# A change to a kernel

A Trainium2 kernel in raw Bass. Each change is traced through the code before it is run; then its result is given, and at the end why.

## The inputs

The reference program's inputs, by name, type and shape:

~~~text
x: float32 [32, 64, 256]
ctx_1024: float32 [32, 1601, 256]
L0_xattn_Wq: float32 [256, 256]
L0_xattn_bq: float32 [256]
L0_xattn_Wk: float32 [256, 256]
L0_xattn_bk: float32 [256]
L0_xattn_Wv: float32 [256, 256]
L0_xattn_bv: float32 [256]
L0_xattn_Wo: float32 [256, 256]
L0_xattn_bo: float32 [256]
L0_attn_Wq: float32 [256, 256]
L0_attn_Wk: float32 [256, 256]
L0_attn_Wv: float32 [256, 256]
L0_attn_Wo: float32 [256, 256]
L0_ffn_w_router: float32 [8, 256]
L0_ffn_w_gate: float32 [512, 256]
L0_ffn_w_down: float32 [8, 256, 512]
~~~

## The kernel

This version passes the check below. Parts that the changes do not touch are left out, as marked.

~~~python
from contextlib import ExitStack
import concourse.bass as bass
from concourse import mybir
F32 = mybir.dt.float32
F32R = mybir.dt.float32r
U32 = mybir.dt.uint32
ALU = mybir.AluOpType
ACT = mybir.ActivationFunctionType
AX = mybir.AxisListType
P = 128
B, TQ, C = 32, 64, 256
S = 1601
H, D = 16, 16
KC = C // P
HM = P // D
HB = HM // 2
HR = P // 2
TILES = -(-S // P)
TAIL_ROWS = S - (TILES - 1) * P
GROUP = 4
GROUPS = -(-TILES // GROUP)
SP = S + 1
VW = D + 1
PAIRS = H // 2
BP = B // 2
E, TOPK, HID = 8, 2, 512
CAPACITY = -(-(B * TQ) * 5 // (E * 4))
KH = HID // P
EPS = 1e-5
GATE_EPS = 1e-6
NEG = -1e30
SCALE = D ** -0.5
HALF_SCALE = D ** -0.25
V_USES = -(-TILES // 2)
A_USES = 8 * (GROUPS - 1) + 2
S0, S1, PV, T = ("S0",), ("S1",), ("PV",), ("T",)
D0, D1, D2 = (("D", n) for n in range(3))
def k_(g, m):
    return ("K", g, m)
def v_(u):
    return ("V", u)
def a_(g, j):
    return ("A", g, j)
SLOTS = [
# ... lines 45 to 52 left out
    [S0, a_(2, 3), D0, S1, a_(2, 4), D1, v_(5), PV, a_(2, 5), D2, T],
    [a_(2, 6), S0, S1, D0, k_(3, 0), a_(2, 7), D1, PV, k_(3, 1), D2, T],
    [S0, a_(3, 0), D0, S1, a_(3, 1), D1, v_(6), PV, D2, T],
    [S0, ("M", 0), D0, S1, ("M", 1), D1, PV, ("XT",), D2, T],
    [S0, D0, S1, PV, D1, ("Q",), D2, T],
]
YZ_ORDER = [it for slot in SLOTS for it in slot if it[0] in ("K", "A", "M", "XT", "Q")]
YZ = {it: n % 2 for n, it in enumerate(YZ_ORDER)}
assert len(YZ_ORDER) % 2 == 0
T_PE = ["o_turned", "on_turned", "cross_out", "ln2_turned", "qk", "v", "s0", "s1", "p_turned0",
        "p_turned1", "pv", "at_turned", "self_out", "ln3_turned", "router", "cumsum", "hidden",
        "down0", "down1", "down2", "down3"]
T_DVE = ["xbo", "rden", "on", "x1", "stat2", "aggr2", "eps2", "xn2", "xnT2", "s0", "s1", "smax", "pT0", "ssum", "srec", "at", "x2", "stat3",
         "aggr3", "eps3", "xn3", "xnT3", "lmax", "esum", "erec", "gates", "top8", "topi", "topf",
         "oh0", "oh1", "mask", "keep", "msum", "kept", "gk", "gsum", "geps", "grec", "comb",
         "den", "sig0", "sig1", "sig2", "sig3", "hid", "y0", "y1", "y2", "y3", "y4", "y5", "y6", "y7"]
T_ACT = ["onT0", "onT1", "qkT", "vb0", "vb1", "p", "pT1", "atT", "gexp", "hexp"]
T_POOL = ["rstd2", "kb00", "kb01", "kb10", "kb11", "ssub", "rstd3"]
T_SLOT = {n: k + (k > T_PE.index("s1")) + (k > T_PE.index("cumsum")) + (k > T_PE.index("hidden"))
          for k, n in enumerate(T_PE)}
PUT_OFF = {"xn2": ("cross_out", 1, 0), "p": ("s1", 2, 0), "ssum": ("p_turned0", 1, 0),
           "xn3": ("self_out", 1, 0), "gates": ("router", 1, 0), "sig0": ("hidden", 1, 0),
           "sig1": ("hidden", 1, 1), "sig2": ("hidden", 1, 2), "sig3": ("hidden", 2, 0),
           "hid": ("hidden", 2, 1)}
T_DRAIN = {
    "o_turned": ("dve", "on"), "on_turned": ("act", "onT1"), "cross_out": ("dve", "x1"),
    "ln2_turned": ("dve", "xnT2"), "qk": ("act", "qkT"), "v": ("act", "vb1"), "s0": ("dve", "s0"),
    "s1": ("dve", "s1"), "p_turned0": ("dve", "pT0"), "p_turned1": ("act", "pT1"),
    "pv": ("dve", "at"), "at_turned": ("act", "atT"), "self_out": ("dve", "x2"),
    "ln3_turned": ("dve", "xnT3"), "router": ("act", "gexp"), "cumsum": ("dve", "keep"),
    "hidden": ("dve", "hid"), "down0": ("dve", "y1"), "down1": ("dve", "y3"),
    "down2": ("dve", "y5"), "down3": ("dve", "y7"),
}
def rows_of(t):
    return P if t < TILES - 1 else TAIL_ROWS
def cols_of(g):
    return min(GROUP * P, SP - g * GROUP * P)
def build(nc, a, out):
    with ExitStack() as ctx:
        def sb(name, shape, dt=F32):
            return ctx.enter_context(nc.sbuf_tensor(name, shape, dt))
        def sem(name):
            return ctx.enter_context(nc.semaphore(name))
        ident = sb("ident", [P, P])
        ones = sb("ones", [P, P])
        tri = sb("tri", [P, P])
# ... lines 99 to 122 left out
        q_max = [sb(f"q_max{n}", [HR + 1, KC, 2, HB * TQ], F32R) for n in range(2)]
        v_sb = [sb(f"v_sb{n}", [P, TILES * H * VW + 2 * D]) for n in range(2)]
        probs = [sb(f"probs{n}", [P, H * TQ]) for n in range(2)]
        q_hi, q_lo = sb("q_hi", [P, KC, HB * TQ], F32R), sb("q_lo", [P, KC, HB * TQ], F32R)
# ... lines 127 to 134 left out
        o_sb = sb("o_sb", [P, 4, 2 * TQ])
        x_res = sb("x_res", [P, C])
        x_bo = x_res
        rden = sb("rden", [P, H])
        attended = sb("attended", [P, 2, C])
# ... lines 140 to 147 left out
        k_block = sb("k_block", [P, 2, KC, HB, TQ])
# ... lines 149 to 152 left out
        hexp = flat_block[:, 0:HID].rearrange("p (m t) -> p m t", t=P)
        hidden = flat_block[:, HID:2 * HID].rearrange("p (m t) -> p m t", t=P)
# ... lines 155 to 159 left out
        y_sb = xn
        s_ps = [ctx.enter_context(nc.psum_tensor(f"s_ps{n}", [P, 2, 512], F32)) for n in range(2)]
        o_ps = ctx.enter_context(nc.psum_tensor("o_ps", [P, 512], F32))
        x_ps = ctx.enter_context(nc.psum_tensor("x_ps", [P, 512], F32))
        yz_ps = [ctx.enter_context(nc.psum_tensor(f"yz_ps{n}", [P, 512], F32)) for n in range(2)]
# ... lines 165 to 170 left out
        res_in = sem("res_in")
        out_done = sem("out_done")
# ... lines 173 to 189 left out
        t_pe, t_dve, t_act, t_pool = sem("t_pe"), sem("t_dve"), sem("t_act"), sem("t_pool")
        def apart(eng):
            eng.sem_inc(wait_carrier, 1)
        def tail_wait(eng, who, name, p):
            s, names = {"pe": (t_pe, T_PE), "dve": (t_dve, T_DVE), "act": (t_act, T_ACT),
                        "pool": (t_pool, T_POOL)}[who]
            eng.wait_ge(s, p * len(names) + names.index(name) + 1)
        N_CONST, N_SPLIT, N_WEIGHTS, N_TAIL_WEIGHTS = 14, 7, 7, 8
        MOVES = 6 * 16
        block = ctx.enter_context(nc.Block())
        def run(eng, step, tail_only, begin):
            begin()
            step(eng, -2, 0, None, main=False, prep=False, qprep=True, tail=False)
            step(eng, -1, 1, None, main=False, prep=True, qprep=True, tail=False)
            step(eng, 0, 0, 0, main=True, prep=True, qprep=True, tail=False)
            step(eng, 1, 1, 0, main=True, prep=True, qprep=True, tail=False)
            with eng.Fori(1, BP - 1) as i:
                step(eng, i * 2, 0, i, main=True, prep=True, qprep=True, tail=True)
                step(eng, i * 2 + 1, 1, i, main=True, prep=True, qprep=True, tail=True)
            step(eng, B - 2, 0, BP - 1, main=True, prep=True, qprep=False, tail=True)
            step(eng, B - 1, 1, BP - 1, main=True, prep=False, qprep=False, tail=True)
            tail_only(BP - 1)
        def pieces():
            return [(t, it) for t in range(TILES) for it in SLOTS[t]]
        def tail_of_slot(c, t):
            return [n for n in T_PE if T_SLOT[n] == c * TILES + t]
        def put_off_to(c, t, j):
            return [n for n, (fill, late, k) in PUT_OFF.items()
                    if T_SLOT[fill] + late == c * TILES + t and k == j]
        def put_off_of(fill):
            return [n for n, (f, _, _) in PUT_OFF.items() if f == fill]
        xr = a["x"].rearrange("b t d -> (b t) d")
        outr = out.rearrange("b t d -> (b t) d")
        ctx_t = a["ctx_t"]
        @block.sync
        def _(sp):
            def begin():
                def load(dst, src):
                    sp.dma_start(dst, src).then_inc(weights_in, 16)
                sp.sem_inc(out_done, 16)
                load(wq[:], a["wq"].rearrange("(k p) n -> p k n", p=P))
                load(staged[0], a["wk"].rearrange("(k p) n -> p k n", p=P))
                load(staged[1], a["wv"].rearrange("(k p) n -> p k n", p=P))
                for dst, n in ((bq, "bq"), (bk, "bk"), (bv, "bv")):
                    load(dst[:], a[n])
                load(bo[:], a["bo"].partition_broadcast(P))
            def late_weights():
                for dst, n in ((wo, "wo"), (sq, "sq"), (sk, "sk"), (sv, "sv"), (so, "so"),
                               (w_router, "router"), (w_gate, "gate"), (w_down, "down")):
                    sp.dma_start(dst[:], a[n].rearrange("(k p) n -> p k n", p=P)).then_inc(tail_weights_in, 16)
            def step(sp, b, c, i, main, prep, qprep, tail):
                if qprep:
                    if main or prep:
                        sp.wait_ge(q_filled, b * 2 + 3)
                    sp.dma_start(xq[:], xr[bass.ds(b * TQ + 2 * TQ, TQ), :]).then_inc(xq_in, 16)
                if prep:
                    stack_q(sp, b + 1, 1 - c, main)
                    load_ctx(sp, b + 1, 3)
                    stack_k(sp, b + 1, 0, main)
                if qprep:
                    load_ctx(sp, b + 2, 0)
                if not main and prep:
                    late_weights()
                if prep:
                    stack_k(sp, b + 1, 1, main)
                if qprep:
                    load_ctx(sp, b + 2, 1)
                if tail and c == 1:
                    store(sp, i - 1)
                if main and c == 1:
                    load_res(sp, i)
                if prep:
                    stack_k(sp, b + 1, 2, main)
                if qprep:
                    load_ctx(sp, b + 2, 2)
                if prep:
                    stack_k(sp, b + 1, 3, main)
            def move(sp, dst, src, done):
                sp.dma_start(dst.bitcast(F32), src.bitcast(F32)).then_inc(done, 16)
            def stack_q(sp, b, c, main):
                sp.wait_ge(q_cut_step, b * 4 + 4)
                apart(sp)
                if main and not (isinstance(b, int) and b == 1):
                    sp.wait_ge(scores_ready, b * TILES - TILES)
                for hf in range(2):
                    rows = slice(hf * HR, (hf + 1) * HR)
                    move(sp, q_pair[c][0:HR, :, hf], q_hi[rows], q_in)
                    move(sp, q_pair[c][HR:P, :, hf], q_hi[rows], q_in)
                    move(sp, q_max[c][0:HR, :, hf], q_lo[rows], q_in)
            def stack_k(sp, b, gr, main):
                n = min(GROUP * P, S - gr * GROUP * P)
                cols = slice(gr * GROUP * P, gr * GROUP * P + n)
                sp.wait_ge(k_lo_made, b * 8 + gr * 2 + 2)
                apart(sp)
                if main:
                    sp.wait_ge(scores_ready, b * TILES - TILES + min(GROUP * gr + GROUP, TILES))
                for hf in range(2):
                    rows = slice(hf * HR, (hf + 1) * HR)
                    move(sp, k_pair[0:HR, :, hf, cols], k_hi[gr % 2][rows, :, 0:n], k_in[gr])
                    move(sp, k_pair[HR:P, :, hf, cols], k_lo[gr % 2][rows, :, 0:n], k_in[gr])
                    move(sp, k_one[0:HR, :, hf, cols], k_hi[gr % 2][rows, :, 0:n], k_in[gr])
            def load_ctx(sp, b, gr):
                if not (isinstance(b, int) and b == 0 and gr == 0):
                    sp.wait_ge(ctx_cut, b * GROUPS + gr)
                n = min(GROUP * P, S - gr * GROUP * P)
                sp.dma_start(ctx_raw[:, :, 0:n],
                             ctx_t[bass.ds(b * C, C), gr * GROUP * P:gr * GROUP * P + n]
                             .rearrange("(k p) s -> p k s", p=P)).then_inc(ctx_in, 16)
            def load_res(sp, p):
                sp.dma_start(x_res[:], xr[bass.ds(p * P, P), :]).then_inc(res_in, 16)
            def store(sp, p):
                tail_wait(sp, "dve", "y7", p)
                sp.dma_start(outr[bass.ds(p * P, P), :], y_sb[:]).then_inc(out_done, 16)
            def tail_only(p):
                store(sp, p)
                sp.wait_ge(out_done, 16 * BP + 16)
            staged = [hidden[:].rearrange("p (k x) n -> p k (x n)", k=KC),
                      hexp[:].rearrange("p (k x) n -> p k (x n)", k=KC)]
            run(sp, step, tail_only, begin)
        @block.gpsimd
        def _(pool):
            g = nc.gpsimd
            def begin():
                n = [0]
                def made(ins):
                    n[0] += 1
                    ins.then_inc(consts_ready, 1)
                    pool.wait_ge(consts_ready, n[0])
                made(g.memset(ones[:], 1.0))
                made(g.affine_select(out=ident[:], in_=ones[:], compare_op=ALU.is_equal, fill=0.0, base=0,
                                     pattern=[[-1, P]], channel_multiplier=1))
                made(g.affine_select(out=tri[:], in_=ones[:], compare_op=ALU.is_ge, fill=0.0, base=0,
                                     pattern=[[1, P]], channel_multiplier=-1))
                made(g.affine_select(out=head_mask[:], in_=ones[:, 0:HM], compare_op=ALU.is_ge, fill=0.0,
                                     base=0, pattern=[[-D, HM]], channel_multiplier=1))
                made(g.affine_select(out=head_mask[:], in_=head_mask[:], compare_op=ALU.is_ge, fill=0.0,
                                     base=D - 1, pattern=[[D, HM]], channel_multiplier=-1))
                made(g.tensor_tensor(block_mask[:], head_mask[:, 0:HB], head_mask[:, HB:HM], ALU.add))
                made(g.affine_select(out=half_mask[:], in_=ones[:, 0:2], compare_op=ALU.is_ge, fill=0.0,
                                     base=0, pattern=[[-TQ, 2]], channel_multiplier=1))
                made(g.affine_select(out=half_mask[:], in_=half_mask[:], compare_op=ALU.is_ge, fill=0.0,
                                     base=TQ - 1, pattern=[[TQ, 2]], channel_multiplier=-1))
                made(g.memset(causal[:], 0.0))
                for lo in (0, TQ):
                    made(g.affine_select(out=causal[lo:lo + TQ, :], in_=causal[lo:lo + TQ, :],
                                         compare_op=ALU.is_ge, fill=NEG, base=0, pattern=[[-1, TQ]],
                                         channel_multiplier=1))
                made(g.iota(iota8[:], pattern=[[1, E]], base=0, channel_multiplier=0,
                            allow_small_or_imprecise_dtypes=True))
                made(g.memset(neg_half[:], -0.5))
                made(g.memset(chosen_before[:], 0.0))
            def cut_q(b):
                v = b * 4
                pool.wait_ge(q_drained, b * 2 + 2)
                if not (isinstance(b, int) and b == 0):
                    pool.wait_ge(q_cut_step, v)
                    pool.wait_ge(q_in, b * MOVES)
                    pool.wait_ge(a_filled, b * A_USES)
                apart(pool)
                g.tensor_copy(qT_hi[:], qT[:]).then_inc(q_cut_step, 1)
                pool.wait_ge(q_cut_step, v + 1)
                spread(q_hi, qT_hi[:].bitcast(F32)).then_inc(q_cut_step, 1)
                g.tensor_tensor(qT_lo[:], qT[:], qT_hi[:].bitcast(F32), ALU.subtract).then_inc(q_cut_step, 1)
                pool.wait_ge(q_cut_step, v + 3)
                spread(q_lo, qT_lo[:]).then_inc(q_cut_step, 1)
            def spread(dst, src):
                shape = [P, KC, HB, TQ]
                mask = block_mask[:].unsqueeze(2).unsqueeze(1).to_broadcast(shape)
                return g.tensor_tensor(dst[:].rearrange("p k (h t) -> p k h t", t=TQ),
                                       src.unsqueeze(2).to_broadcast(shape), mask, ALU.mult)
            def cut_ctx(b, c, gr):
                n = cols_of(gr)
                pool.wait_ge(ctx_in, (b * GROUPS + gr + 1) * 16)
                if gr >= 2:
                    pool.wait_ge(v_filled, b * V_USES + 2 * gr - 2)
                elif not (isinstance(b, int) and b == 0):
                    pool.wait_ge(v_filled, b * V_USES - 1 + gr)
                src = ctx_raw[:, :, 0:n]
                hi, lo = ctx_hi[gr % 2][:, :, 0:n], ctx_lo[gr % 2][:, :, 0:n]
                apart(pool)
                g.tensor_copy(hi, src).then_inc(ctx_hi_made, 1)
                pool.wait_ge(ctx_hi_made, b * GROUPS + gr + 1)
                g.tensor_tensor(lo, src, hi.bitcast(F32), ALU.subtract).then_inc(ctx_cut, 1)
            def rstd(s, mv, p):
                g.tensor_tensor(mv[:, 3:4], mv[:, 2:3], neg_half[0:p, :], ALU.pow).then_inc(s, 1)
            def step(pool, b, c, i, main, prep, qprep, tail):
                if prep:
                    cut_q(b + 1)
                for t in range(TILES):
                    if prep and t in (3, 6):
                        cut_ctx(b + 1, 1 - c, t // 3 + 1)
                    if qprep and t in (9, 11):
                        cut_ctx(b + 2, c, (t - 9) // 2)
                    if qprep and t == 10:
                        pool.wait_ge(q_norm_step, b * 4 + 11)
                        rstd(q_rstd, xq_mv, TQ)
                    if tail:
                        for n in tail_of_slot(c, t):
                            tail_part(n, i - 1)
            def tail_part(n, p):
                if n in ("cross_out", "self_out"):
                    k = "2" if n == "cross_out" else "3"
                    tail_wait(pool, "dve", "eps" + k, p)
                    rstd(t_pool, t_mv, P)
                elif n == "qk":
                    tail_wait(pool, "act", "qkT", p)
                    shape = [P, HB, TQ]
                    for bb in range(2):
                        for m in range(KC):
                            src = sqkT[:, 1, m, bb * TQ:(bb + 1) * TQ]
                            g.tensor_tensor(k_block[:, bb, m], src.unsqueeze(1).to_broadcast(shape),
                                            block_mask[:].unsqueeze(2).to_broadcast(shape),
                                            ALU.mult).then_inc(t_pool, 1)
                elif n == "s1":
                    tail_wait(pool, "dve", "smax", p)
                    g.tensor_tensor(s_sb[:], s_sb[:], s_max[:].unsqueeze(2).to_broadcast([P, H, TQ]),
                                    ALU.subtract).then_inc(t_pool, 1)
            def tail_only(p):
                for n in T_PE:
                    tail_part(n, p)
            run(pool, step, tail_only, begin)
        @block.scalar
        def _(act):
            s = nc.scalar
            def begin():
                pass
            def exp_tile(b, c, t):
                par, r = (c + t) % 2, rows_of(t)
                act.wait_ge(scores_ready, b * TILES + t + 1)
                if not (isinstance(b, int) and b == 0 and t < 2):
                    act.wait_ge(pv_done, b * TILES + t - 1)
                s.activation(probs[par][0:r, :], s_ps[par][0:r].rearrange("p a n -> p (a n)"),
                             ACT.Exp).then_inc(probs_ready, 1)
            def k_part(b, gr, m):
                n = cols_of(gr)
                if m == 0:
                    if gr >= 2:
                        act.wait_ge(k_in[gr - 2], b * MOVES + MOVES)
                    elif not (isinstance(b, int) and b == 0):
                        act.wait_ge(k_in[gr + 2], b * MOVES)
                act.wait_ge(k_filled, b * 8 + gr * 2 + m + 1)
                s.activation(k_hi[gr % 2][:, m, 0:n],
                             yz_ps[YZ[("K", gr, m)]][:, 0:n], ACT.Identity,
                             bias=bk[:, m:m + 1]).then_inc(k_hi_made, 1)
            def max_part(b, c, m):
                act.wait_ge(max_turned, b * 2 + m + 1)
                s.activation(q_max[c][HR:HR + 1, m].rearrange("o h n -> o (h n)"),
                             yz_ps[YZ[("M", m)]][HR:HR + 1, :], ACT.Copy).then_inc(max_rows_made, 1)
            def v_part(b, c, u):
                act.wait_ge(v_filled, b * V_USES + u + 1)
                n = 2 if 2 * u + 1 < TILES else 1
                r = rows_of(2 * u)
                dst = v_sb[c][0:r, 2 * u * H * VW:(2 * u + n) * H * VW].rearrange("p (h d) -> p h d", d=VW)
                src = x_ps[0:r, 0:n * C].rearrange("p (h d) -> p h d", d=D)
                s.activation(dst[:, :, 0:D], src, ACT.Copy).then_inc(v_copied, 1)
            def tail_deferred(n, p):
                if n == "p":
                    tail_wait(act, "pool", "ssub", p)
                    s.activation(s_sb[:], s_sb[:], ACT.Exp).then_inc(t_act, 1)
            def tail_part(n, p):
                if n not in ("on_turned", "qk", "v", "p_turned1", "at_turned", "router", "hidden"):
                    return
                tail_wait(act, "pe", n, p)
                if n == "on_turned":
                    for k in range(KC):
                        s.activation(tT[:, k, :], x_ps[:, k * P:(k + 1) * P], ACT.Identity,
                                     bias=bv[:, k:k + 1]).then_inc(t_act, 1)
                elif n == "qk":
                    s.activation(sqkT[:].rearrange("p j k t -> p (j k t)"), x_ps[:], ACT.Copy,
                                 scale=HALF_SCALE).then_inc(t_act, 1)
                elif n == "v":
                    src = x_ps[:].rearrange("p (b q h d) -> p (b q) h d", b=2, q=PAIRS, h=2)
                    for h in range(2):
                        dst = v_block[:].rearrange("p b q h d -> p (b q) h d")
                        s.activation(dst[:, :, h, :], src[:, :, h, :], ACT.Copy,
                                     scale=half_mask[:, h:h + 1]).then_inc(t_act, 1)
                elif n == "p_turned1":
                    s.activation(pT[:, 4:8, :], x_ps[:].rearrange("p (q t) -> p q t", q=4),
                                 ACT.Copy).then_inc(t_act, 1)
                elif n == "at_turned":
                    s.activation(tT[:], x_ps[:, 0:KC * P].rearrange("p (k t) -> p k t", k=KC),
                                 ACT.Copy).then_inc(t_act, 1)
                elif n == "router":
                    tail_wait(act, "dve", "lmax", p)
                    s.activation(gate[:, 0, :], x_ps[:, 0:E], ACT.Exp, bias=gcol[:, 0:1]).then_inc(t_act, 1)
                elif n == "hidden":
                    s.activation(hexp[:].rearrange("p m t -> p (m t)"), x_ps[:], ACT.Exp,
                                 scale=-1.0).then_inc(t_act, 1)
            def step(act, b, c, i, main, prep, qprep, tail):
                if not main and not prep:
                    act.wait_ge(weights_in, 16 * N_WEIGHTS)
                    act.wait_ge(consts_ready, N_CONST)
                for t, it in pieces():
                    if it == S1 and main:
                        exp_tile(b, c, t)
                    elif it[0] == "K" and prep:
                        k_part(b + 1, it[1], it[2])
                    elif it[0] == "M" and prep:
                        max_part(b + 1, 1 - c, it[1])
                    elif it[0] == "V" and prep:
                        if it[1] == 0 and not main:
                            act.wait_ge(split_ready, N_SPLIT)
                        v_part(b + 1, 1 - c, it[1])
                    elif it[0] == "D" and tail:
                        for n in put_off_to(c, t, it[1]):
                            tail_deferred(n, i - 1)
                    elif it == T and tail:
                        for n in tail_of_slot(c, t):
                            tail_part(n, i - 1)
            def tail_only(p):
                for n in T_PE:
                    tail_part(n, p)
                    for d in put_off_of(n):
                        tail_deferred(d, p)
            run(act, step, tail_only, begin)
        @block.vector
        def _(dve):
            v = nc.vector
            def begin():
                n = [0]
                def made(ins):
                    n[0] += 1
                    ins.then_inc(split_ready, 1)
                    dve.wait_ge(split_ready, n[0])
                made(v.memset(v_sb[0][:], 1.0))
                made(v.memset(v_sb[1][:], 1.0))
                dve.wait_ge(consts_ready, N_CONST)
                made(v.memset(k_one[HR:HR + 1].bitcast(F32), 1.0))
                dve.wait_ge(weights_in, 16 * N_WEIGHTS)
                for src, hi, lo in ((hidden, wk_hi, wk_lo), (hexp, wv_hi, wv_lo)):
                    src = src[:].rearrange("p (k x) n -> p k (x n)", k=KC)
                    made(v.tensor_copy(hi[:], src))
                    made(v.tensor_tensor(lo[:], src, hi[:].bitcast(F32), ALU.subtract))
            def k_part(b, gr, m):
                n = cols_of(gr)
                dve.wait_ge(k_hi_made, b * 8 + gr * 2 + m + 1)
                v.scalar_tensor_tensor(out=k_lo[gr % 2][:, m, 0:n], in0=yz_ps[YZ[("K", gr, m)]][:, 0:n],
                                       scalar=bk[:, m:m + 1], in1=k_hi[gr % 2][:, m, 0:n].bitcast(F32),
                                       op0=ALU.add, op1=ALU.subtract).then_inc(k_lo_made, 1)
# ... lines 529 to 541 left out
            def max_part(b):
                dve.wait_ge(a_reduced, b * A_USES + A_USES)
                v.tensor_reduce(neg_max[:], maxima[:].rearrange("p g q -> p q g"), AX.X, ALU.max,
                                negate=True).then_inc(neg_max_made, 1)
            def norm_stats(b):
                dve.wait_ge(xq_in, b * 16 + 16)
                v.bn_stats(xq_stat[:], xq[:]).then_inc(q_norm_step, 1)
                dve.wait_ge(q_norm_step, b * 4 + 1)
                apart(dve)
                v.bn_aggr(xq_mv[:, 0:2], xq_stat[:]).then_inc(q_norm_step, 1)
                dve.wait_ge(q_norm_step, b * 4 + 2)
                v.tensor_scalar(xq_mv[:, 2:3], xq_mv[:, 1:2], EPS, None, ALU.add).then_inc(q_norm_step, 1)
            def norm_apply(b):
                dve.wait_ge(q_rstd, b + 1)
                v.tensor_scalar(xq[:], xq[:], xq_mv[:, 0:1], xq_mv[:, 3:4], ALU.subtract,
                                ALU.mult).then_inc(q_norm_step, 1)
            def xt_part(b):
                dve.wait_ge(q_filled, b * 2 + 1)
                v.tensor_copy(xqT[:].rearrange("p k t -> p (k t)"),
                              yz_ps[YZ[("XT",)]][:, 0:KC * TQ]).then_inc(q_drained, 1)
            def q_part(b):
                dve.wait_ge(q_filled, b * 2 + 2)
                if not (isinstance(b, int) and b == 0):
                    dve.wait_ge(q_cut_step, b * 4)
                for m in range(KC):
                    ins = v.tensor_scalar(qT[:, m, :], yz_ps[YZ[("Q",)]][:, m * TQ:(m + 1) * TQ],
                                          bq[:, m:m + 1], SCALE, ALU.add, ALU.mult)
                ins.then_inc(q_drained, 1)
            def copy_o(b, c, i):
                dve.wait_ge(pv_done, b * TILES + TILES)
                src = o_ps[:, 0:4 * TQ].rearrange("p (g t) -> p g t", g=4)
                v.tensor_copy(o_sb[:, :, c * TQ:(c + 1) * TQ], src).then_inc(o_copied, 1)
            def bcast(ap, shape, axis):
                return ap.unsqueeze(axis).to_broadcast(shape)
            def counted(p):
                def done(ins, name):
                    ins.then_inc(t_dve, 1)
                    tail_wait(dve, "dve", name, p)
                return done
            def tail_deferred(n, p):
                done = counted(p)
                if n in ("xn2", "xn3"):
                    k, x = n[2], (x1 if n == "xn2" else x2)
                    tail_wait(dve, "pool", "rstd" + k, p)
                    done(v.tensor_scalar(xn[:], x[:], t_mv[:, 0:1], t_mv[:, 3:4], ALU.subtract, ALU.mult),
                         "xn" + k)
                elif n == "ssum":
                    tail_wait(dve, "act", "p", p)
                    done(v.tensor_reduce(s_sum[:], s_sb[:], AX.X, ALU.add), "ssum")
                    done(v.reciprocal(s_rec[:], s_sum[:]), "srec")
                elif n == "gates":
                    tail_wait(dve, "act", "gexp", p)
                    done(v.tensor_reduce(gcol[:, 1:2], gate[:, 0, :], AX.X, ALU.add), "esum")
                    done(v.reciprocal(gcol[:, 2:3], gcol[:, 1:2]), "erec")
                    done(v.tensor_scalar(gate[:, 1, :], gate[:, 0, :], gcol[:, 2:3], None, ALU.mult), "gates")
                    apart(dve)
                    done(v.max(gate[:, 2, :], gate[:, 1, :]), "top8")
                    apart(dve)
                    done(v.max_index(top_i[:], gate[:, 2, :], gate[:, 1, :]), "topi")
                    done(v.tensor_copy(gate[:, 3, :], top_i[:]), "topf")
                    for k in range(TOPK):
                        done(v.tensor_scalar(gate[:, 4 + k, :], iota8[:], gate[:, 3, k:k + 1], None,
                                             ALU.is_equal), f"oh{k}")
                    done(v.tensor_tensor(gate[:, 6, :], gate[:, 4, :], gate[:, 5, :], ALU.add), "mask")
                elif n.startswith("sig"):
                    if n == "sig0":
                        tail_wait(dve, "act", "hexp", p)
                        done(v.tensor_scalar(hexp, hexp, 1.0, None, ALU.add), "den")
                    m = int(n[3])
                    done(v.reciprocal(hexp[:, m, :], hexp[:, m, :]), n)
                elif n == "hid":
                    done(v.tensor_tensor(hidden.rearrange("p m t -> p (m t)"), x_ps[:],
                                         hexp.rearrange("p m t -> p (m t)"), ALU.mult), n)
            def tail_part(n, p):
                done = counted(p)
                def norm(x, k):
                    done(v.bn_stats(t_stat[:], x[:]), "stat" + k)
                    apart(dve)
                    done(v.bn_aggr(t_mv[:, 0:2], t_stat[:]), "aggr" + k)
                    done(v.tensor_scalar(t_mv[:, 2:3], t_mv[:, 1:2], EPS, None, ALU.add), "eps" + k)
                if n not in ("on_turned", "qk", "v", "p_turned1", "at_turned", "hidden"):
                    tail_wait(dve, "pe", n, p)
                if n == "o_turned":
                    dve.wait_ge(res_in, p * 16 + 16)
                    done(v.tensor_tensor(x_bo[:], x_res[:], bo[:], ALU.add), "xbo")
                    o = x_ps[:].rearrange("p (h d) -> p h d", d=2 * D)
                    done(v.reciprocal(rden[:].unsqueeze(2), o[:, :, D:D + 1]), "rden")
                    done(v.tensor_tensor(on[:].rearrange("p (h d) -> p h d", d=D), o[:, :, 0:D],
                                         bcast(rden[:], [P, H, D], 2), ALU.mult), "on")
                elif n == "cross_out":
                    done(v.tensor_tensor(x1[:], x_ps[:, 0:C], x_bo[:], ALU.add), "x1")
                    dve.wait_ge(out_done, p * 16 + 16)
                    norm(x1, "2")
                elif n in ("ln2_turned", "ln3_turned"):
                    done(v.tensor_copy(xnT[:].rearrange("p k t -> p (k t)"), x_ps[:, 0:KC * P]),
                         "xnT" + n[2])
                elif n in ("s0", "s1"):
                    m = int(n[1])
                    done(v.tensor_tensor(s_sb[:, m * HM:(m + 1) * HM, :],
                                         x_ps[:].rearrange("p (h t) -> p h t", t=TQ),
                                         bcast(causal[:], [P, HM, TQ], 1), ALU.add), n)
                    if m == 1:
                        done(v.tensor_reduce(s_max[:], s_sb[:], AX.X, ALU.max), "smax")
                elif n == "p_turned0":
                    done(v.tensor_copy(pT[:, 0:4, :], x_ps[:].rearrange("p (q t) -> p q t", q=4)), "pT0")
                elif n == "pv":
                    done(v.tensor_tensor(on[:].rearrange("p (h d) -> p h d", d=D),
                                         x_ps[:, 0:C].rearrange("p (h d) -> p h d", d=D),
                                         bcast(s_rec[:], [P, H, D], 2), ALU.mult), "at")
                elif n == "self_out":
                    done(v.tensor_tensor(x2[:], x_ps[:, 0:C], x1[:], ALU.add), "x2")
                    norm(x2, "3")
                elif n == "router":
                    done(v.tensor_reduce(gcol[:, 0:1], x_ps[:, 0:E], AX.X, ALU.max, negate=True), "lmax")
                elif n == "cumsum":
                    done(v.tensor_scalar(gate[:, 7, :], x_ps[:, 0:E], float(CAPACITY), None, ALU.is_le),
                         "keep")
                    done(v.tensor_tensor(chosen_before[:], chosen_before[:], gate[:, 6, :], ALU.add), "msum")
                    done(v.tensor_tensor(gate[:, 8, :], gate[:, 6, :], gate[:, 7, :], ALU.mult), "kept")
                    done(v.tensor_tensor(gate[:, 9, :], gate[:, 8, :], gate[:, 1, :], ALU.mult), "gk")
                    done(v.tensor_reduce(gcol[:, 3:4], gate[:, 9, :], AX.X, ALU.add), "gsum")
                    done(v.tensor_scalar(gcol[:, 4:5], gcol[:, 3:4], GATE_EPS, None, ALU.add), "geps")
                    done(v.reciprocal(gcol[:, 5:6], gcol[:, 4:5]), "grec")
                    done(v.tensor_scalar(gate[:, 10, :], gate[:, 9, :], gcol[:, 5:6], None, ALU.mult), "comb")
                elif n.startswith("down"):
                    for k in range(2):
                        e = 2 * int(n[4]) + k
                        done(v.scalar_tensor_tensor(out=y_sb[:], in0=x_ps[:, k * C:(k + 1) * C],
                                                    scalar=gate[:, 10, e:e + 1],
                                                    in1=(x2 if e == 0 else y_sb)[:], op0=ALU.mult,
                                                    op1=ALU.add), f"y{e}")
            def step(dve, b, c, i, main, prep, qprep, tail):
                for t, it in pieces():
                    if it[0] == "K" and prep:
                        k_part(b + 1, it[1], it[2])
                    elif it[0] == "A" and prep:
                        a_part(b + 1, 1 - c, it[1], it[2])
                        if it == a_(GROUPS - 1, 1):
                            max_part(b + 1)
                    elif it == PV and qprep and t == 9:
                        norm_stats(b + 2)
                    elif it == PV and qprep and t == 10:
                        norm_apply(b + 2)
                    elif it[0] == "XT" and qprep:
                        xt_part(b + 2)
                    elif it[0] == "Q" and qprep:
                        q_part(b + 2)
                    elif it[0] == "D" and tail:
                        for n in put_off_to(c, t, it[1]):
                            tail_deferred(n, i - 1)
                    elif it == T and tail:
                        for n in tail_of_slot(c, t):
                            tail_part(n, i - 1)
                if main:
                    if c == 0 and not (isinstance(i, int) and i == 0):
                        tail_wait(dve, "pe", "o_turned", i - 1)
                    copy_o(b, c, i)
            def tail_only(p):
                for n in T_PE:
                    tail_part(n, p)
                    for d in put_off_of(n):
                        tail_deferred(d, p)
            run(dve, step, tail_only, begin)
        @block.tensor
        def _(pe):
            mm, tr = nc.tensor.matmul, nc.tensor.transpose
            last_x = [None]
            def x_free():
                if last_x[0] is not None:
                    last_x[0]()
# ... lines 712 to 725 left out
            def three(out_, wt_hi, wt_lo, mv_hi, mv_lo):
                n = 0
                for k in range(KC):
                    for w_, m_ in ((wt_hi, mv_hi), (wt_hi, mv_lo), (wt_lo, mv_hi)):
                        ins = mm(out_, w_[:, k], m_[:, k], start=(n == 0), stop=(n == 3 * KC - 1))
                        n += 1
                return ins
            def full(out_, w_, m_, chunks):
                for k in range(chunks):
                    ins = mm(out_, w_(k), m_(k), start=(k == 0), stop=(k == chunks - 1))
                return ins
            def k_part(b, gr, m):
                n, cols = cols_of(gr), slice(m * P, (m + 1) * P)
                if m == 0:
                    pe.wait_ge(ctx_cut, b * GROUPS + gr + 1)
                ch, cl = ctx_hi[gr % 2][:, :, 0:n], ctx_lo[gr % 2][:, :, 0:n]
                three(yz_ps[YZ[("K", gr, m)]][:, 0:n], wk_hi[:, :, cols], wk_lo[:, :, cols], ch,
                      cl).then_inc(k_filled, 1)
            def v_part(b, u):
                x_free()
                for t in range(2 * u, min(2 * u + 2, TILES)):
                    gr, r = t // GROUP, rows_of(t)
                    cols = slice((t % GROUP) * P, (t % GROUP) * P + r)
                    ins = three(x_ps[0:r, (t % 2) * C:(t % 2 + 1) * C], ctx_hi[gr % 2][:, :, cols],
                                ctx_lo[gr % 2][:, :, cols], wv_hi[:], wv_lo[:])
                ins.then_inc(v_filled, 1)
                last_x[0] = lambda: pe.wait_ge(v_copied, b * V_USES + u + 1)
# ... lines 753 to 767 left out
            def scores(b, c, t, m):
                par, r = (c + t) % 2, rows_of(t)
                if m == 0:
# ... lines 771 to 775 left out
                    if not (isinstance(b, int) and b == 0 and t < 2):
                        pe.wait_ge(probs_ready, b * TILES + t - 1)
                cols = slice(t * P, t * P + r)
                for hf in range(2):
# ... lines 780 to 784 left out
            def pv(b, c, t):
                par, r = (c + t) % 2, rows_of(t)
                pe.wait_ge(probs_ready, b * TILES + t + 1)
                if t == 0:
                    pe.wait_ge(v_copied, b * V_USES + V_USES)
# ... lines 790 to 800 left out
            def max_turn(b, m):
                pe.wait_ge(neg_max_made, b + 1)
                for j in range(4):
                    q = 4 * m + j
                    ins = mm(yz_ps[YZ[("M", m)]][HR:HR + 1, j * P:(j + 1) * P], neg_max[:, q:q + 1],
                             ident[:], start=True, stop=True)
                ins.then_inc(max_turned, 1)
            def xt_part(b):
                pe.wait_ge(q_norm_step, b * 4 + 4)
                apart(pe)
                for k in range(KC):
                    ins = tr(yz_ps[YZ[("XT",)]][:, k * TQ:(k + 1) * TQ], xq[:, k * P:(k + 1) * P],
                             ident[0:TQ, 0:TQ])
                ins.then_inc(q_filled, 1)
            def q_part(b):
                pe.wait_ge(q_drained, b * 2 + 1)
                for m in range(KC):
                    ins = full(yz_ps[YZ[("Q",)]][:, m * TQ:(m + 1) * TQ],
                               lambda k: wq[:, k, m * P:(m + 1) * P], lambda k: xqT[:, k, :], KC)
                ins.then_inc(q_filled, 1)
            def tail_part(n, p):
                def need(who, name):
                    tail_wait(pe, who, name, p)
                x_free()
                if n == "o_turned":
# ... lines 826 to 828 left out
                elif n in ("on_turned", "at_turned", "ln2_turned", "ln3_turned"):
                    need("dve", {"on": "on", "at": "at", "ln2": "xn2", "ln3": "xn3"}[n.split("_")[0]])
                    src = xn if n[0:2] == "ln" else on
                    for k in range(KC):
                        ins = tr(x_ps[:, k * P:(k + 1) * P], src[:, k * P:(k + 1) * P], ident[:])
                elif n in ("cross_out", "self_out"):
                    need("act", "onT1" if n == "cross_out" else "atT")
                    w = wo if n == "cross_out" else so
                    ins = full(x_ps[:, 0:C], lambda k: tT[:, k, :], lambda k: w[:, k, :], KC)
                elif n == "qk":
                    need("dve", "xnT2")
                    for j, w in enumerate((sq, sk)):
                        for m in range(KC):
                            ins = full(x_ps[:, (KC * j + m) * P:(KC * j + m + 1) * P],
                                       lambda k: w[:, k, m * P:(m + 1) * P], lambda k: xnT[:, k, :], KC)
                elif n == "v":
                    for bb in range(2):
                        for half in range(2):
                            ins = full(x_ps[half * TQ:(half + 1) * TQ, bb * C:(bb + 1) * C],
                                       lambda k: xnT[:, k, bb * TQ:(bb + 1) * TQ],
                                       lambda k: sv[:, k, :], KC)
                elif n in ("s0", "s1"):
                    m = int(n[1])
                    need("pool", "kb11")
                    apart(pe)
                    for hf in range(2):
# ... lines 855 to 860 left out
                        if hf == 0:
                            ins.then_inc(first_half_done, 1)
                            pe.wait_ge(first_half_done, p * 2 + m + 1)
                            apart(pe)
                elif n in ("p_turned0", "p_turned1"):
                    need("act", "p")
                    flat = s_sb[:].rearrange("p h t -> p (h t)")
                    for j in range(4):
                        q = 4 * int(n[-1]) + j
                        ins = tr(x_ps[:, j * P:(j + 1) * P], flat[:, q * P:(q + 1) * P], ident[:])
                elif n == "pv":
                    need("act", "pT1")
                    for bb in range(2):
                        for q in range(PAIRS):
                            ins = mm(x_ps[bb * TQ:(bb + 1) * TQ, q * 2 * D:(q + 1) * 2 * D],
                                     pT[:, q, bb * TQ:(bb + 1) * TQ], v_block[:, bb, q].rearrange("p h d -> p (h d)"),
                                     start=True, stop=True)
                elif n == "router":
                    need("dve", "xnT3")
                    ins = full(x_ps[:, 0:E], lambda k: xnT[:, k, :], lambda k: w_router[:, k, :], KC)
                elif n == "cumsum":
                    need("dve", "mask")
                    mm(x_ps[:, 0:E], tri[:], gate[:, 6, :], start=True, stop=False)
                    ins = mm(x_ps[:, 0:E], ones[:], chosen_before[:], start=False, stop=True)
                elif n == "hidden":
                    for m in range(KH):
                        ins = full(x_ps[:, m * P:(m + 1) * P], lambda k: w_gate[:, k, m * P:(m + 1) * P],
                                   lambda k: xnT[:, k, :], KC)
                elif n.startswith("down"):
                    need("dve", "hid")
                    j = int(n[4])
                    ins = full(x_ps[:], lambda k: hidden[:, k, :],
                               lambda k: w_down[:, k, j * 512:(j + 1) * 512], KH)
                ins.then_inc(t_pe, 1)
                last_x[0] = lambda: tail_wait(pe, *T_DRAIN[n], p)
            def begin():
                pe.wait_ge(consts_ready, N_CONST)
                pe.wait_ge(split_ready, N_SPLIT)
                pe.wait_ge(weights_in, 16 * N_WEIGHTS)
            def step(pe, b, c, i, main, prep, qprep, tail):
                if main and c == 0:
                    last_x[0] = lambda: pe.wait_ge(v_copied, b * V_USES + V_USES)
                    if isinstance(b, int) and b == 0:
                        pe.wait_ge(tail_weights_in, 16 * N_TAIL_WEIGHTS)
                for t, it in pieces():
                    if it in (S0, S1) and main:
                        scores(b, c, t, (S0, S1).index(it))
                    elif it[0] == "V" and prep:
                        v_part(b + 1, it[1])
                    elif it[0] == "K" and prep:
                        yz_free(it, b)
                        k_part(b + 1, it[1], it[2])
                    elif it[0] == "A" and prep:
                        yz_free(it, b)
                        a_part(b + 1, it[1], it[2])
                    elif it[0] == "M" and prep:
                        yz_free(it, b)
                        max_turn(b + 1, it[1])
                    elif it[0] == "XT" and qprep:
                        yz_free(it, b)
                        xt_part(b + 2)
                    elif it[0] == "Q" and qprep:
                        yz_free(it, b)
                        q_part(b + 2)
                    elif it == PV and main and t:
                        pv(b, c, t - 1)
                    elif it == T and tail:
                        for n in tail_of_slot(c, t):
                            tail_part(n, i - 1)
                if main:
                    pv(b, c, TILES - 1)
            def tail_only(p):
                for n in T_PE:
                    tail_part(n, p)
            run(pe, step, tail_only, begin)
def kernel(**inputs):
# ... lines 937 to 939 left out
    def turned(w):
        return np.ascontiguousarray(np.swapaxes(w, -1, -2))
    def columns(v):
        return np.ascontiguousarray(v.reshape(KC, P).T)
# ... lines 944 to 957 left out
    aps = {n: nc.dram_tensor(f"in_{n}", v.shape, F32, kind="ExternalInput").ap() for n, v in arrays.items()}
    out = nc.dram_tensor("out", (B, TQ, C), F32, kind="ExternalOutput").ap()
# ... lines 960 to 963 left out
~~~

## The check

Each version is built for the chip and then run in the instruction-level simulator with its race detector on. The run must end, and the outputs must be finite and agree with the reference within bounds. A version can fail by a data race, a semaphore race, a deadlock, NaN or inf, wrong values, a read of memory that it has not written, or a refusal by the build. The simulator fills memory that was never written with NaN and refuses most reads of bytes that still belong to an earlier tile.

## Change 1, to the kernel above

~~~diff
--- before.py
+++ after.py
@@ -65,22 +65,22 @@
 T_DVE = ["xbo", "rden", "on", "x1", "stat2", "aggr2", "eps2", "xn2", "xnT2", "s0", "s1", "smax", "pT0", "ssum", "srec", "at", "x2", "stat3",
          "aggr3", "eps3", "xn3", "xnT3", "lmax", "esum", "erec", "gates", "top8", "topi", "topf",
          "oh0", "oh1", "mask", "keep", "msum", "kept", "gk", "gsum", "geps", "grec", "comb",
-         "den", "sig0", "sig1", "sig2", "sig3", "hid", "y0", "y1", "y2", "y3", "y4", "y5", "y6", "y7"]
-T_ACT = ["onT0", "onT1", "qkT", "vb0", "vb1", "p", "pT1", "atT", "gexp", "hexp"]
-T_POOL = ["rstd2", "kb00", "kb01", "kb10", "kb11", "ssub", "rstd3"]
-T_SLOT = {n: k + (k > T_PE.index("s1")) + (k > T_PE.index("cumsum")) + (k > T_PE.index("hidden"))
+         "den", "sig0", "sig1", "sig2", "sig3", "y0", "y1", "y2", "y3", "y4", "y5", "y6", "y7"]
+T_ACT = ["onT0", "onT1", "qkT", "vb0", "vb1", "p", "pT1", "atT", "gexp", "hexp", "hcopy"]
+T_POOL = ["rstd2", "kb00", "kb01", "kb10", "kb11", "ssub", "rstd3", "hid"]
+T_SLOT = {n: k + (k > T_PE.index("s1")) + (k > T_PE.index("cumsum")) + 2 * (k > T_PE.index("hidden"))
           for k, n in enumerate(T_PE)}
-PUT_OFF = {"xn2": ("cross_out", 1, 0), "p": ("s1", 2, 0), "ssum": ("p_turned0", 1, 0),
+PUT_OFF = {"xn2": ("cross_out", 1, 0), "p": ("s1", 2, 1), "ssum": ("p_turned0", 1, 0),
            "xn3": ("self_out", 1, 0), "gates": ("router", 1, 0), "sig0": ("hidden", 1, 0),
            "sig1": ("hidden", 1, 1), "sig2": ("hidden", 1, 2), "sig3": ("hidden", 2, 0),
-           "hid": ("hidden", 2, 1)}
+           "hid": ("hidden", 2, 2)}
 T_DRAIN = {
     "o_turned": ("dve", "on"), "on_turned": ("act", "onT1"), "cross_out": ("dve", "x1"),
     "ln2_turned": ("dve", "xnT2"), "qk": ("act", "qkT"), "v": ("act", "vb1"), "s0": ("dve", "s0"),
     "s1": ("dve", "s1"), "p_turned0": ("dve", "pT0"), "p_turned1": ("act", "pT1"),
     "pv": ("dve", "at"), "at_turned": ("act", "atT"), "self_out": ("dve", "x2"),
     "ln3_turned": ("dve", "xnT3"), "router": ("act", "gexp"), "cumsum": ("dve", "keep"),
-    "hidden": ("dve", "hid"), "down0": ("dve", "y1"), "down1": ("dve", "y3"),
+    "hidden": ("act", "hcopy"), "down0": ("dve", "y1"), "down1": ("dve", "y3"),
     "down2": ("dve", "y5"), "down3": ("dve", "y7"),
 }
 def rows_of(t):
@@ -254,10 +254,6 @@
                     stack_k(sp, b + 1, 1, main)
                 if qprep:
                     load_ctx(sp, b + 2, 1)
-                if tail and c == 1:
-                    store(sp, i - 1)
-                if main and c == 1:
-                    load_res(sp, i)
                 if prep:
                     stack_k(sp, b + 1, 2, main)
                 if qprep:
@@ -295,13 +291,7 @@
                 sp.dma_start(ctx_raw[:, :, 0:n],
                              ctx_t[bass.ds(b * C, C), gr * GROUP * P:gr * GROUP * P + n]
                              .rearrange("(k p) s -> p k s", p=P)).then_inc(ctx_in, 16)
-            def load_res(sp, p):
-                sp.dma_start(x_res[:], xr[bass.ds(p * P, P), :]).then_inc(res_in, 16)
-            def store(sp, p):
-                tail_wait(sp, "dve", "y7", p)
-                sp.dma_start(outr[bass.ds(p * P, P), :], y_sb[:]).then_inc(out_done, 16)
             def tail_only(p):
-                store(sp, p)
                 sp.wait_ge(out_done, 16 * BP + 16)
             staged = [hidden[:].rearrange("p (k x) n -> p k (x n)", k=KC),
                       hexp[:].rearrange("p (k x) n -> p k (x n)", k=KC)]
@@ -384,8 +374,16 @@
                         pool.wait_ge(q_norm_step, b * 4 + 11)
                         rstd(q_rstd, xq_mv, TQ)
                     if tail:
+                        for j in range(3):
+                            for n in put_off_to(c, t, j):
+                                tail_deferred(n, i - 1)
                         for n in tail_of_slot(c, t):
                             tail_part(n, i - 1)
+            def tail_deferred(n, p):
+                if n == "hid":
+                    tail_wait(pool, "act", "hcopy", p)
+                    tail_wait(pool, "dve", "sig3", p)
+                    g.tensor_tensor(hidden, hidden, hexp, ALU.mult).then_inc(t_pool, 1)
             def tail_part(n, p):
                 if n in ("cross_out", "self_out"):
                     k = "2" if n == "cross_out" else "3"
@@ -407,12 +405,19 @@
             def tail_only(p):
                 for n in T_PE:
                     tail_part(n, p)
+                    for d in put_off_of(n):
+                        tail_deferred(d, p)
             run(pool, step, tail_only, begin)
         @block.scalar
         def _(act):
             s = nc.scalar
             def begin():
                 pass
+            def load_res(act, p):
+                act.dma_start(x_res[:], xr[bass.ds(p * P, P), :]).then_inc(res_in, 16)
+            def store(act, p):
+                tail_wait(act, "dve", "y7", p)
+                act.dma_start(outr[bass.ds(p * P, P), :], y_sb[:]).then_inc(out_done, 16)
             def exp_tile(b, c, t):
                 par, r = (c + t) % 2, rows_of(t)
                 act.wait_ge(scores_ready, b * TILES + t + 1)
@@ -475,6 +480,8 @@
                 elif n == "hidden":
                     s.activation(hexp[:].rearrange("p m t -> p (m t)"), x_ps[:], ACT.Exp,
                                  scale=-1.0).then_inc(t_act, 1)
+                    s.activation(hidden[:].rearrange("p m t -> p (m t)"), x_ps[:],
+                                 ACT.Copy).then_inc(t_act, 1)
             def step(act, b, c, i, main, prep, qprep, tail):
                 if not main and not prep:
                     act.wait_ge(weights_in, 16 * N_WEIGHTS)
@@ -490,6 +497,10 @@
                         if it[1] == 0 and not main:
                             act.wait_ge(split_ready, N_SPLIT)
                         v_part(b + 1, 1 - c, it[1])
+                    elif it == T and t == TILES - 1 and c == 1 and main:
+                        if tail:
+                            store(act, i - 1)
+                        load_res(act, i)
                     elif it[0] == "D" and tail:
                         for n in put_off_to(c, t, it[1]):
                             tail_deferred(n, i - 1)
@@ -501,6 +512,7 @@
                     tail_part(n, p)
                     for d in put_off_of(n):
                         tail_deferred(d, p)
+                store(act, p)
             run(act, step, tail_only, begin)
         @block.vector
         def _(dve):
@@ -609,9 +621,6 @@
                         done(v.tensor_scalar(hexp, hexp, 1.0, None, ALU.add), "den")
                     m = int(n[3])
                     done(v.reciprocal(hexp[:, m, :], hexp[:, m, :]), n)
-                elif n == "hid":
-                    done(v.tensor_tensor(hidden.rearrange("p m t -> p (m t)"), x_ps[:],
-                                         hexp.rearrange("p m t -> p (m t)"), ALU.mult), n)
             def tail_part(n, p):
                 done = counted(p)
                 def norm(x, k):
@@ -887,7 +896,7 @@
                         ins = full(x_ps[:, m * P:(m + 1) * P], lambda k: w_gate[:, k, m * P:(m + 1) * P],
                                    lambda k: xnT[:, k, :], KC)
                 elif n.startswith("down"):
-                    need("dve", "hid")
+                    need("pool", "hid")
                     j = int(n[4])
                     ins = full(x_ps[:], lambda k: hidden[:, k, :],
                                lambda k: w_down[:, k, j * 512:(j + 1) * 512], KH)
~~~

### Trace

1. The diff in order.
 - `T_DVE` loses "hid"; `T_ACT` gains "hcopy" after "hexp"; `T_POOL` gains "hid" at the end; the `T_SLOT` term for names after "hidden" becomes `2 *`.
 - `PUT_OFF`: "p" goes from index 0 to 1, "hid" from 1 to 2. `T_DRAIN["hidden"]` becomes ("act", "hcopy").
 - SP loses `store` and `load_res` (`x_res`, `y_sb`, `res_in`, `out_done`).
 - Pool gains `tail_deferred` (in-place product `hidden * hexp`), called in `step` and `tail_only`.
 - ACT gains `load_res`, `store`, a copy of `x_ps` into `hidden`, and an `elif` for T at the last tile. DVE loses its "hid" branch.
 - PE "down" waits on ("pool", "hid").
 Left out in part: early `SLOTS`, `yz_free`, `scores`, `a_part`, the "o_turned" lines of PE, and `flat_block`.

2. Slot numbers. `TILES` is 13, so a pair of steps has slots 0 to 25. s1 is 7, p_turned0 is 8+1 = 9, router 15, cumsum 16, hidden 16+2 = 18. down0 is 17+2+2 = 21, and down3 is 24. Nothing falls beyond 25. sig0 to sig2 are in slot 19, sig3 in slot 20 at D0, hid in slot 20 at index 2, before T of slot 21, where down0 is.

3. Does the new ACT `elif` swallow tail work? `elif it == T and t == TILES - 1 and c == 1 and main` stands ahead of `elif it == T and tail`, so slot 25 loses its ACT tail parts. By step 2, slot 25 holds no name. Nothing is lost.

4. Do the counters still match issue order? ACT: p at slot 9 D1 comes after vb1 (slot 5) and before pT1 (slot 10); hexp and hcopy are issued last, in list order. Pool: rstd2, four kb, ssub, rstd3 (slot 13), hid (slot 20), eight names. DVE: sig3 (slot 20), then y0 (slot 21). `tail_wait` takes `len(names)`, so the strides become 11, 8 and one fewer on DVE. For p = 1 the hid target is 8+8 = 16. `tail_only` issues the same sequences, since `put_off_of("hidden")` follows hidden on Pool.

5. Is p at D1 too late, or a cycle? Slot 9 is `[a_(2, 6), S0, S1, D0, k_(3, 0), a_(2, 7), D1, PV, k_(3, 1), D2, T]`. ACT handles K(3,0), then p; p waits for ssub, issued by Pool at t=7 after smax. PE's p_turned0 is at T of slot 9, and ssum on DVE at slot 10. The waits point backwards in slot order.

6. Who writes `hidden` before Pool reads it? ACT copies `x_ps` into it and increments `t_act`; Pool executes `tail_wait(pool, "act", "hcopy", p)` and `tail_wait(pool, "dve", "sig3", p)`. All of `hexp` is final by sig3, because each DVE instruction is followed by a wait on its own count. The operands are in SBUF, so the Trainium skill's ban on GpSimd touching PSUM is not met. `den` on DVE touches only `hexp`, a column range apart from `hidden`.

7. Could hcopy overwrite live bytes? Among the earlier readers of `hidden` are the down matmuls of p-1, which PE issues before hidden of p; ACT waits `t_pe` for hidden of p, and the Trainium skill says matmuls complete in program order. If `flat_block` is the 1024 columns of `k_block`, its readers s0 and s1 of p also precede hidden on PE. Pool's kb writes of p+1 follow qkT of p+1, hence the downs of p. At the start, `hidden` stages weights; ACT waits `split_ready` for 7 before its first V copy. These cases close.

8. Is `x_ps` kept until both ACT reads end? `T_DRAIN["hidden"]` names hcopy, which ACT issues after hexp; the next `x_free` waits on its count. The DVE read of that bank is gone. Down0 then waits for Pool's hid. Pool at t=7 needs sig3, which DVE issues at D0 of slot 20; no cycle.

9. Store and load on ACT. In the double step with i = 1, ACT at t=12 waits y7 of p = 0, stores it, then loads `x_res` for p = 1. x1 of p = 0 has read `x_bo` long before y7. o_turned of p = 1 waits `res_in` for 32, in the double step with i = 2. At i = 0, `tail` is false and only the load runs. At i = 15, store(14) and load(15), then `tail_only` stores 15. Sixteen stores plus the initial 16 meet SP's 16*16+16 = 272.

10. Can different increments meet `out_done`? SP adds 16 at begin. DVE at p = 0 waits for 16 before y7 of p = 0, and store(0) waits for y7, so only SP's addition can meet that wait. At p = 1 the wait for 32 precedes y7 of p = 1 and store(1). One store is in flight at a time. The same reasoning covers `res_in`: load(i) follows y7 of i-1, after DVE's wait for load i-1.

11. Can ACT stall for ever at t=12? y7 is at T of slot 24, t=11; PE and DVE reach it with exp tiles up to t=11 at most, which ACT has issued. No cycle.

12. Later down3: what guards `x_ps` over the pair boundary? PE at c == 0 replaces `last_x` by a wait on `v_copied`, dropping y7. Before the change down3 was in slot 23, t=10, and PE's Q in slot 25 waits `q_drained` for XT, which DVE issues at t=11, after y7. Now y7 at T of t=11 follows XT on DVE, so that cover is gone. What else orders it?

13. o_turned reads `o_sb`, written by `copy_o` at the end of the DVE step, after y7; its PE wait is unprinted, but that data needs one. From tile 0's probabilities onward, PE waits on ACT work issued after `store`, which waited for y7; pv(0) at slot 1 is such a wait. The remaining window is a V item in slot 0 ahead of those.

14. In that window the second yz item reuses Q's bank: 38 items are an even count, and Q is last on bank 1. The drain of Q is DVE's `q_part` at t=12, after y7. In printed slots 8 and 10 a V comes after two yz items, so such an order in slot 0 would close it. The positions in slot 0 and `yz_free` are left out, so a race is not shown by printed lines.

15. Weighing: the riskiest access is the first `x_ps` write after down3 of the former pair, covered by the Q drain of step 14. The new `hidden` path closes with hcopy, sig3 and the PE wait on Pool. No printed line leads to a failure; the forecast is a pass, with a data race in the boundary window as the main doubt.

Verdict before the run: it passes the check (chance of passing: 75 in 100).

### Result

The version passed the check.

## Why change 1 passed

A near version failed with a data race:

~~~text
RaceCondition: Single-core race (core 0)
READ(k_block) without proper synchronization with prior op WRITE(k_block) which is Activation instruction #1147, but this READ is only synchronized with Activation instructions through #1146.
Prior Instruction I-1619 : ACT Activation out=[dt.float32@k_block_set+512:[[1024, 128], [1, 512]]] in=[dt.float32@x_ps_set:[[512, 128], [1, 512]], 0, 1, 0] func=ActivationFunctionType.Copy  update:S[t_act]++1
[cut]
~~~

From that version to this one:

~~~diff
--- before.py
+++ after.py
@@ -382,4 +382,5 @@
             def tail_deferred(n, p):
                 if n == "hid":
+                    tail_wait(pool, "act", "hcopy", p)
                     tail_wait(pool, "dve", "sig3", p)
                     g.tensor_tensor(hidden, hidden, hexp, ALU.mult).then_inc(t_pool, 1)
~~~

The place easiest to break is the new path into `hidden`. ACT copies `x_ps` into it as "hcopy", after "hexp"; Pool then multiplies it in place by `hexp`. The line that keeps this right is `tail_wait(pool, "act", "hcopy", p)`.

The other wait, `tail_wait(pool, "dve", "sig3", p)`, cannot replace it. DVE's "den" waits for "hexp"; in the last step, where `prep` is False and DVE has no K part that waits on later ACT work, and in `tail_only`, sig3 carries ACT's progress only as far as "hexp".

The near version lacks exactly that line. Its message shows this: the prior write is an ACT `Copy` from `x_ps` into `k_block_set+512`, 512 columns wide, which is `hidden = flat_block[:, HID:2 * HID]`. It is Activation instruction #1147, while the reader is synchronized only through #1146, likely the "hexp" `Exp`. The printed message does not name the reader; Pool's product is likely, being the access whose wait differs.

The deciding rule fits the message and is borne out by the code: a wait orders only the instructions that its count or chain covers, and a later ACT instruction needs a wait that covers it. In the kernel before the change no such hand-over existed: DVE's product read `x_ps` directly and wrote `hidden`. What the near version would do on the chip was not run.

The trace in hindsight. The forecast was right. Step 6 decided it: it quoted both Pool waits and tied `hidden` to "hcopy" and `hexp` to sig3. Step 8 closed the reuse of `x_ps` after "hcopy".

Step 7 rested on "If `flat_block` is the 1024 columns of `k_block`"; the message's `k_block_set+512` with a row of 1024 supports it, as does the shape 2·2·4·64 = 1024. Step 13 took PV in slot 1, a left-out line, as given. Steps 12 to 14 left a boundary doubt about slot 0 and `yz_free`; the pass shows no race there in the simulator, and the chip was not run.

To carry over. When one engine issues two writes and a consumer on another engine gets a wait through a third engine, check which of the two writes that chain covers; a wait reached through the first says nothing of the second.
